# A change to a kernel

A Trainium2 kernel in raw Bass. Each change is traced through the code before it is run; then its result is given, and at the end why.

## The inputs

From the reference program:

~~~python
kernel_name = 'mk_prb_d2_jaxref_r4_fd5a7d'
~~~

The reference program's inputs, by name, type and shape:

~~~text
L0_attn_x: float32 [8, 512, 256]
L0_attn_W_DQ: float32 [128, 16]
L0_attn_W_UQ: float32 [16, 128]
L0_attn_W_DKV: float32 [256, 16]
L0_attn_W_UKV: float32 [32, 256]
L0_attn_W_QR: float32 [64, 16]
L0_attn_W_KR: float32 [64, 16]
L0_attn_W_O: float32 [16, 16]
L0_attn_q_norm_w: float32 [16]
L0_attn_k_norm_w: float32 [16]
L0_ffn_router_weight: float32 [8, 256]
L0_ffn_router_bias: float32 [8]
L0_ffn_gate_up_proj: float32 [8, 1024, 256]
L0_ffn_gate_up_proj_bias: float32 [8, 1024]
L0_ffn_down_proj: float32 [8, 256, 512]
L0_ffn_down_proj_bias: float32 [8, 256]
L1_attn_Wq: float32 [256, 256]
L1_attn_Wk: float32 [256, 256]
L1_attn_Wv: float32 [256, 256]
L1_attn_Wo: float32 [256, 256]
L1_ffn_ln1_w: float32 [256]
L1_ffn_ln2_w: float32 [256]
L1_ffn_Wq: float32 [256, 256]
L1_ffn_Wk: float32 [256, 64]
L1_ffn_Wv: float32 [256, 64]
L1_ffn_Wo: float32 [256, 256]
L1_ffn_Wr: float32 [256, 8]
L1_ffn_Wg: float32 [8, 256, 512]
L1_ffn_Wu: float32 [8, 256, 512]
L1_ffn_Wd: float32 [8, 512, 256]
~~~

## The kernel

This version passes the check below. Parts that the changes do not touch are left out, as marked.

~~~python
from contextlib import ExitStack
import numpy as np
import concourse.bass as bass
from concourse import mybir
P = 128
F32 = mybir.dt.float32
F32R = mybir.dt.float32r
BF16 = mybir.dt.bfloat16
I32 = mybir.dt.int32
ALU = mybir.AluOpType
ACT = mybir.ActivationFunctionType
AX = mybir.AxisListType
RMAX = bass.bass_isa.ReduceOp.max
B, T, D = 8, 512, 256
H, HD = 16, 16
HKV = 4
E, F = 8, 512
NT = T // P
DC = D // P
FC = F // P
NP = H // 2
NTOK = B * T
TS = 256
XR = D + E
BLOCKS = NTOK // TS + 1
PAD_BLOCKS = 16
ROWS = (E * BLOCKS + PAD_BLOCKS) * TS
GU, DN = DC * 2 * F, FC * D
GB = 2 * GU + 16
CHOICES = (4, 2)
TABLE = 80
TILES = (9, 5)
UP_AT = ((range(NP), range(NP)), ((0, 2, 4, 6, 7), (1, 3, 5, 6, 7)))
BURST_AT = ((NP - 1,), ())
SW = 64
SHIFT = 3 * HD
MASKED = -1.0e30
KEPT = 3.0e38
LN_EPS, QK_EPS, RMS_EPS = 1e-5, 1.1920929e-07, 1e-5
ALPHA, LIMIT = 1.702, 7.0
NEWTON = 21
Q_UNITS = []
K_UNITS = []
for _j in range(2):
    Q_UNITS += [[(_j, 3, 0, 512)], [(_j, 2, 0, 384), (_j, 0, 384, 128)], [(_j, 1, 0, 256)]]
    K_UNITS += [[(_j, 0, 0, 512)], [(_j, 3, 0, 128), (_j, 1, 128, 384)], [(_j, 2, 0, 256)]]
NU = len(Q_UNITS)
PT_AT = {0: 0, 2: 512, 3: 768, 1: 896}
PT_W = 1280
class Chain:
    def __init__(self, eng, sem):
        self.eng, self.sem, self.n = eng, sem, 0
    def __call__(self, ins):
        self.n += 1
        ins.then_inc(self.sem, 1)
        self.eng.wait_ge(self.sem, self.n)
class Ring:
    def __init__(self, banks):
        self.banks, self.uses, self.at = banks, [], {}
    def add(self, name, engine):
        self.at[name] = len(self.uses)
        self.uses.append(engine)
    def bank(self, name):
        return self.banks[self.at[name] % len(self.banks)]
    def full(self, name):
        return self.at[name] + 1
    def before(self, name):
        n = self.at[name] - len(self.banks)
        if n < 0:
            return None
        return self.uses[n], self.uses[:n + 1].count(self.uses[n])
def bcast(ap, axis, n):
    shape = list(ap.shape)
    shape.insert(axis, n)
    return ap.unsqueeze(axis).broadcast_to(shape)
def program(nc, dram, outs):
    ctx = ExitStack()
    with ctx:
        build(nc, dram, outs, ctx)
def build(nc, dram, outs, ctx):
    def sb(name, shape, dt=F32, stack=ctx):
        if stack is not ctx:
            name = f"{name}_{nc.next_id()}"
        return stack.enter_context(nc.sbuf_tensor(name, shape, dt))
    out = outs["out"]
    x_rows = dram["x"].rearrange("(b t p) d -> b p t d", p=P, t=NT)
    out_rows = out.rearrange("(b t p) d -> b p t d", p=P, t=NT)
    x1_dram = nc.dram_tensor("x1_scratch", [NTOK, D], F32).ap()
    z_dram = nc.dram_tensor("z_scratch", [NTOK, D], F32).ap()
    xs_dram = nc.dram_tensor("xs_scratch", [ROWS, XR], F32).ap()
    ys_dram = nc.dram_tensor("ys_scratch", [TILES[0] * B * TS, D], F32).ap()
    wu_dram = [nc.dram_tensor(f"wu{i}_scratch", [E, P, GB], F32).ap() for i in range(2)]
    wd_dram = [nc.dram_tensor(f"wd{i}_scratch", [E, P, 2 * DN], F32).ap() for i in range(2)]
    xs_blocks = xs_dram.rearrange("(n t p) d -> n p t d", p=P, t=2)
    ys_blocks = ys_dram.rearrange("(n t p) d -> n p t d", p=P, t=2)
    x1_rows = x1_dram.rearrange("(b t p) d -> b p t d", p=P, t=NT)
    z_rows = z_dram.rearrange("(b t p) d -> b p t d", p=P, t=NT)
    banks = [ctx.enter_context(nc.psum_tensor(f"bank{i}", [P, 512], F32)) for i in range(8)]
    x_banks, gate_bank, up_bank, down_bank = banks[0:2], banks[2], banks[3], banks[4]
    ident = sb("ident", [P, P])
    ident_bf = sb("ident_bf", [P, P], BF16)
    masks_bf = sb("masks_bf", [P, 2, 2, P], BF16)
    causal = sb("causal", [P, P])
    tie = sb("tie", [P, E, E])
    flag = sb("flag", [P, 8])
    minus_half = sb("minus_half", [P, NT])
    flag_all = sb("flag_all", [P, 8])
    upper = sb("upper", [P, P])
    ones = sb("ones", [P, P])
    pick = sb("pick", [P, 4, E])
    first = sb("first", [P, E])
    steps = sb("steps", [P, BLOCKS])
    count = sb("count", [P, TABLE])
    running = sb("running", [P, E])
    base = sb("base", [P, NT, E])
    slots = [sb("slots0", [P, B * NT, 4], I32), sb("slots1", [P, B * NT, 2], I32)]
    table = sb("table", [P, 2, TABLE], I32)
    ends = sb("ends", [P, E], I32)
    flag_int = sb("flag_int", [P, 1], I32)
    acc = sb("acc", [P, B * NT, D])
    V = [sb(f"V{i}", [P, NT, H, HD + 1]) for i in range(2)]
    xT = sb("xT", [P, DC, T])
    stats = [sb(f"stats{i}", [P, 64]) for i in range(2)]
    rt = sb("rt", [P, 8, NT * E])
    def sem_maker():
        made = []
        def new(name):
            s = nc.alloc_semaphore(f"{name}_{nc.next_id()}")
            made.append(s)
            return s
        def done():
            nc.clear_and_free_semaphores(made)
            nc.all_engine_barrier()
        return new, done
    def setup():
        new, done = sem_maker()
        with ExitStack() as st:
            masks = sb("masks", [P, 2, P], F32, st)
            loaded, cast, filled = new("loaded"), new("cast"), new("filled")
            with nc.Block() as block:
                @block.sync
                def _(sp):
                    for to, name in ((ident, "c_ident"), (masks, "c_masks"), (causal, "c_causal"), (tie, "c_tie"), (upper, "c_upper"),
                                     (pick, "c_pick"), (first, "c_first"), (running, "c_first"), (steps, "c_steps"),
                                     (count, "c_count")):
                        sp.dma_start(to[tuple(slice(None) for _ in to.shape)], dram[name]).then_inc(loaded, 16)
                    for b in range(B):
                        sp.dma_start(acc[:, NT * b:NT * (b + 1), :], x_rows[b]).then_inc(loaded, 16)
                    sp.wait_ge(loaded, 16 * (10 + B))
                @block.vector
                def _(dve):
                    for i in range(2):
                        dve.memset(V[i][:, :, :, HD:HD + 1], 1.0).then_inc(filled, 1)
                    dve.memset(flag[:, :], 0.0).then_inc(filled, 1)
                    dve.memset(minus_half[:, :], -0.5).then_inc(filled, 1)
                    dve.memset(ones[:, :], 1.0).then_inc(filled, 1)
                    dve.wait_ge(loaded, 16 * (10 + B))
                    dve.tensor_copy(ident_bf[:, :], ident[:, :]).then_inc(cast, 1)
                    dve.tensor_copy(masks_bf[:, :, :, :], bcast(masks[:, :, :], 2, 2)).then_inc(cast, 1)
                    dve.wait_ge(cast, 2)
                    dve.wait_ge(filled, 5)
            done()
    def fold(weights):
        new, done = sem_maker()
        with ExitStack() as st:
            dq = sb("f_dq", [P, P], F32, st)
            uq = sb("f_uq", [P, HD], F32, st)
            dkv = sb("f_dkv", [P, 2, P], F32, st)
            ukv = sb("f_ukv", [P, 2, 2 * HD], F32, st)
            kr = sb("f_kr", [64, P], F32, st)
            qr = sb("f_qr", [64, HD], F32, st)
            wo = sb("f_wo", [HD, HD], F32, st)
            av = sb("f_av", [HD, P], F32, st)
            four = sb("f_four", [P, 4, HD], F32, st)
            bm = sb("f_bm", [P, 8], F32, st)
            loaded, products, copied, value = new("loaded"), new("products"), new("copied"), new("value")
            ps, pv = banks[0], banks[1]
            with nc.Block() as block:
                @block.sync
                def _(sp):
                    for to, name in ((dq, "dq"), (uq, "uq"), (dkv, "dkv"), (ukv, "ukv"), (kr, "kr"),
                                     (qr, "qr"), (wo, "wo"), (bm, "c_block")):
                        sp.dma_start(to[tuple(slice(None) for _ in to.shape)], dram[name]).then_inc(loaded, 16)
                @block.tensor
                def _(pe):
                    pe.wait_ge(loaded, 16 * 8)
                    pe.matmul(ps[:, 0:16], dq[:, :], uq[:, :], start=True, stop=True)
                    for c in range(2):
                        pe.matmul(ps[:, 16:32], dkv[:, c, :], ukv[:, c, 0:HD], start=(c == 0), stop=(c == 1))
                    pe.matmul(ps[:, 32:48], kr[:, :], qr[:, :], start=True, stop=True)
                    for c in range(2):
                        mm = pe.matmul(pv[0:HD, 0:P], ukv[:, c, HD:2 * HD], dkv[:, c, :],
                                       start=(c == 0), stop=(c == 1))
                    mm.then_inc(products, 1)
                    pe.wait_ge(value, 1)
                    pe.matmul(ps[:, 48:64], av[:, :], wo[:, :], start=True, stop=True).then_inc(products, 1)
                @block.vector
                def _(dve):
                    dve.wait_ge(products, 1)
                    dve.tensor_copy(av[:, :], pv[0:HD, 0:P]).then_inc(value, 1)
                    dve.wait_ge(products, 2)
                    dve.tensor_copy(four[:, :, :], ps[:, 0:64].rearrange("p (m o) -> p m o", m=4)).then_inc(copied, 1)
                    dve.wait_ge(copied, 1)
                    for m in range(4):
                        dve.tensor_tensor(weights[:, m, :].rearrange("p (h o) -> p h o", o=HD),
                                          bcast(four[:, m, :], 1, 8), bcast(bm[:, :], 2, HD),
                                          ALU.mult).then_inc(copied, 1)
                    dve.wait_ge(copied, 5)
            done()
    def choose(dve, chain, lg, big, k, sel_ready, lg_ready):
        cmp = [big[:, n, :].rearrange("p (t i j) -> p t i j", t=NT, i=E) for n in range(2)]
        other, own = bcast(lg, 2, E), bcast(lg, 3, E)
        dve.tensor_tensor(cmp[0], other, own, ALU.is_gt).then_inc(chain.sem, 1)
        chain.n += 1
        chain(dve.tensor_tensor(cmp[1], other, own, ALU.is_equal))
        chain(dve.tensor_tensor(big[:, 1, :].rearrange("p (t n) -> p t n", t=NT),
                                big[:, 1, :].rearrange("p (t n) -> p t n", t=NT),
                                bcast(tie[:, :, :].rearrange("p i j -> p (i j)"), 1, NT), ALU.mult))
        chain(dve.tensor_tensor(big[:, 0, :], big[:, 0, :], big[:, 1, :], ALU.add))
        chain(dve.tensor_reduce(rt[:, 1, :], big[:, 0, :].rearrange("p (n j) -> p n j", j=E), AX.X, ALU.add))
        dve.tensor_scalar(rt[:, 2, :], rt[:, 1, :], float(k), None, ALU.is_lt).then_inc(sel_ready, 1)
        chain(dve.reduce_max(rt[:, 3, 0:NT], lg, AX.X))
        dve.tensor_tensor(rt[:, 4, :].rearrange("p (t e) -> p t e", e=E), lg, bcast(rt[:, 3, 0:NT], 2, E),
                          ALU.subtract).then_inc(lg_ready, 1)
    def weigh(dve, chain, comb_ready):
        chain(dve.tensor_tensor(rt[:, 5, :], rt[:, 5, :], rt[:, 2, :], ALU.mult))
        chain(dve.reduce_sum(rt[:, 3, 8:8 + NT], rt[:, 5, :].rearrange("p (t e) -> p t e", e=E), AX.X))
        chain(dve.reciprocal(rt[:, 3, 16:16 + NT], rt[:, 3, 8:8 + NT]))
        dve.tensor_tensor(rt[:, 6, :].rearrange("p (t e) -> p t e", e=E),
                          rt[:, 5, :].rearrange("p (t e) -> p t e", e=E),
                          bcast(rt[:, 3, 16:16 + NT], 2, E), ALU.mult).then_inc(comb_ready, 1)
    def place(dve, chain, bank, big, k, to, rank_used, slot_ready):
        before = bank[:, 64:96].rearrange("p (t e) -> p t e", e=E)
        total = bank[:, 96:128].rearrange("p (t e) -> p t e", e=E)
        chain(dve.tensor_copy(base[:, 0, :], running[:, :]))
        for t in range(1, NT):
            chain(dve.tensor_tensor(base[:, t, :], base[:, t - 1, :], total[:, t - 1, :], ALU.add))
        chain(dve.tensor_tensor(running[:, :], base[:, NT - 1, :], total[:, NT - 1, :], ALU.add))
        dve.tensor_tensor(base[:, :, :], before, base[:, :, :], ALU.add).then_inc(rank_used[0], 1)
        dve.wait_ge(*rank_used)
        chosen = big[:, 0, 0:NT * k * E].rearrange("p (t k e) -> p t k e", t=NT, k=k)
        chain(dve.tensor_tensor(chosen, bcast(rt[:, 1, :].rearrange("p (t e) -> p t e", e=E), 2, k),
                                bcast(pick[:, 0:k, :], 1, NT), ALU.is_equal))
        chain(dve.tensor_tensor(chosen, chosen, bcast(base[:, :, :], 2, k), ALU.mult))
        chain(dve.tensor_reduce(big[:, 1, 0:NT * k], big[:, 0, 0:NT * k * E].rearrange("p (n e) -> p n e", e=E), AX.X,
                                ALU.add))
        dve.tensor_copy(to, big[:, 1, 0:NT * k].rearrange("p (t k) -> p t k", t=NT)).then_inc(slot_ready, 1)
    def route_first():
        new, done = sem_maker()
        with ExitStack() as st:
            wr, rb, db = sb("wr", [P, DC, E], F32, st), sb("rb", [P, E], F32, st), sb("db", [E, D], F32, st)
            cT, big = sb("cT", [E, T], F32, st), sb("big", [P, 2, NT * E * E], F32, st)
            rows = [sb(f"rows{i}", [P, NT, XR], F32, st) for i in range(4)]
# ... lines 254 to 260 left out
            loaded, padded = new("loaded"), new("padded")
# ... lines 262 to 273 left out
            with nc.Block() as block:
                @block.sync
                def _(sp):
                    for to, name in ((wr, "wr0"), (rb, "rb0"), (db, "db0")):
                        sp.dma_start(to[tuple(slice(None) for _ in to.shape)], dram[name]).then_inc(loaded, 16)
                    sp.dma_start(extra[:, :, 0:8], dram["gub"]).then_inc(loaded, 16)
                    sp.dma_start(extra[:, :, 8:16], dram["c_hot"]).then_inc(loaded, 16)
# ... lines 281 to 306 left out
                def _(pool):
# ... lines 308 to 313 left out
                    for b in range(B):
                        if b + 2 < B:
# ... lines 316 to 319 left out
                        for t in range(NT):
                            for k in range(CHOICES[0]):
                                at = bass.IndirectOffsetOnAxis(slots[0][:, NT * b + t, k:k + 1], 0)
                                pool.indirect_dma_start(xs_dram, at, rows[b % 4][:, t, :], None).then_inc(scattered[b % 4], 16)
                    for i in range(4):
                        pool.wait_ge(scattered[i], 16 * NT * CHOICES[0] * (B // 4))
                @block.scalar
                def _(act):
# ... lines 328 to 334 left out
                    for b in range(B):
                        if b + 1 < B:
# ... lines 337 to 348 left out
                def _(dve):
                    chain = Chain(dve, step)
                    dve.memset(empty[:, :, :], 0.0).then_inc(cleared, 1)
                    dve.wait_ge(loaded, 16 * 5)
# ... lines 353 to 365 left out
                    def rows_of(b):
# ... lines 367 to 370 left out
                        for t in range(NT):
                            dve.tensor_scalar(rows[b % 4][:, t, 0:D], acc[:, NT * b + t, :], small[:, 8 + 2 * t:9 + 2 * t],
                                              small[:, 4 + t:5 + t], ALU.subtract, ALU.mult).then_inc(xn_ready, 1)
# ... lines 374 to 377 left out
                    for b in range(B):
# ... lines 379 to 381 left out
                        dve.tensor_tensor(lg, bank[:, 0:NT * E].rearrange("p (t e) -> p t e", e=E),
                                          bcast(rb[:, :], 1, NT), ALU.add).then_inc(lg_taken, 1)
                        dve.wait_ge(lg_taken, b + 1)
                        choose(dve, chain, lg, big, CHOICES[0], sel_ready, lg_ready)
                        if b + 2 < B:
# ... lines 387 to 390 left out
                        dve.tensor_scalar(rows[b % 4][:, :, D:XR], rt[:, 6, :].rearrange("p (t e) -> p t e", e=E), 0.5, None,
                                          ALU.mult).then_inc(w_ready, 1)
# ... lines 393 to 395 left out
                        if b + 2 < B:
# ... lines 397 to 410 left out
                def _(pe):
                    pe.wait_ge(loaded, 16 * 5)
                    def logits(b):
# ... lines 414 to 416 left out
                        for c in range(DC):
                            for t in range(NT):
                                mm = pe.transpose(banks[2 * (b % 2) + c][:, P * t:P * (t + 1)],
                                                  rows[b % 4][:, t, P * c:P * (c + 1)], ident[:, :])
# ... lines 421 to 430 left out
                    for b in range(B):
                        if b + 1 < B:
# ... lines 433 to 435 left out
                        pe.matmul(banks[4 + b % 2][:, 64:96], upper[:, :], rt[:, 2, :], start=True, stop=True)
# ... lines 437 to 441 left out
                        for t in range(NT):
                            mm = pe.transpose(banks[6][0:E, P * t:P * (t + 1)], rt[:, 6, E * t:E * (t + 1)], ident[:, :])
# ... lines 444 to 452 left out
    def tabulate(layer, more=()):
        new, done = sem_maker()
        with ExitStack() as st:
# ... lines 456 to 462 left out
            own = slots[layer][:, 0:B * NT, :].rearrange("p n k -> p (n k)")
            at = sb("at", [P, 2, B * NT * k], F32, st)
            beyond = sb("beyond", [P, B * NT * k, E], F32, st)
            move = sb("move", [P, 2, E], F32, st)
            step, tabled, cleared, padded = new("step"), new("tabled"), new("cleared"), new("padded")
            with nc.Block() as block:
                @block.vector
                def _(dve):
# ... lines 471 to 474 left out
                    chain(dve.tensor_tensor(over[:, :, :], bcast(n[:, 0, :], 2, BLOCKS), bcast(steps[:, :], 1, E), ALU.is_gt))
                    chain(dve.tensor_reduce(n[:, 1, :], over[:, :, :], AX.X, ALU.add))
                    chain(dve.tensor_tensor(below[:, :, :], tie[:, :, :], bcast(n[:, 1, :], 1, E), ALU.mult))
                    chain(dve.tensor_reduce(n[:, 2, :], below[:, :, :], AX.X, ALU.add))
                    chain(dve.tensor_tensor(n[:, 3, :], n[:, 2, :], n[:, 1, :], ALU.add))
                    chain(dve.tensor_tensor(past[:, :, :], bcast(count[:, :], 2, E), bcast(n[:, 3, :], 1, TABLE), ALU.is_ge))
                    chain(dve.tensor_reduce(which[:, 0, :], past[:, :, :], AX.X, ALU.add))
                    chain(dve.tensor_tensor(past[:, :, :], past[:, :, :], bcast(n[:, 3, :], 1, TABLE), ALU.mult))
                    chain(dve.reduce_max(which[:, 1, :], past[:, :, :], AX.X))
                    chain(dve.tensor_tensor(which[:, 2, :], count[:, :], which[:, 1, :], ALU.subtract))
                    chain(dve.scalar_tensor_tensor(which[:, 2, :], which[:, 0, :], float(BLOCKS), which[:, 2, :], ALU.mult,
# ... lines 486 to 491 left out
                    chain(dve.scalar_tensor_tensor(move[:, 0, :], n[:, 2, :], float(TS), first[:, :], ALU.mult, ALU.subtract))
                    chain(dve.tensor_copy(move[:, 1, :], move[:, 0, :]))
                    chain(dve.tensor_tensor(move[:, 1, 1:E], move[:, 0, 1:E], move[:, 0, 0:E - 1], ALU.subtract))
                    chain(dve.tensor_tensor(beyond[:, :, :], bcast(at[:, 0, :], 2, E), bcast(first[:, :], 1, B * NT * k), ALU.is_ge))
                    chain(dve.tensor_tensor(beyond[:, :, :], beyond[:, :, :], bcast(move[:, 1, :], 1, B * NT * k), ALU.mult))
# ... lines 497 to 510 left out
    def stage(its, kind, moe, mem, general=False):
# ... lines 512 to 548 left out
        pt_ready = new("pt_ready")
# ... lines 550 to 570 left out
        with block as block:
            @block.tensor
            def _(pe):
# ... lines 574 to 579 left out
                def turn(name, who, blocks):
                    bank = take(name, who)
                    for n, b in enumerate(blocks):
                        mm = pe.transpose(bank[:, P * n:P * (n + 1)], b, ident[:, :])
# ... lines 584 to 690 left out
                def outputs(G):
                    n, p = divmod(G, NP)
                    if moe:
                        pe.wait_ge(pt_ready, 4 * (G + 1))
# ... lines 695 to 738 left out
                def ranks(n):
                    pe.wait_ge(sel_ready, n + 1)
                    bank = take(f"K{n}", "dve")
                    pe.matmul(bank[:, 64:96], upper[:, :], rt[:, 2, :], start=True, stop=True)
# ... lines 743 to 896 left out
                    if n + 2 < nb and p == 6:
                        load_rows(n + 2)
                    if spm and n and p == 2:
                        store_z(n - 1)
                        load_residual(n)
                    if gqa and p == 5:
                        store_parts(n)
                        if n + 1 < nb:
                            load_parts(n + 1)
                if spm:
                    store_z(nb - 1)
                    sp.wait_ge(z_stored, 16 * nb)
                if moe:
                    for i in range(2):
                        sp.wait_ge(y_out[i], 16 * len(range(i, tiles, 2)))
                if gqa:
                    for i in range(3):
                        sp.wait_ge(x1_saved[i], 16 * len(range(i, nb, 3)))
                    sp.wait_ge(parts_out, 64 * nb)
            @block.gpsimd
            def _(pool):
                chain = Chain(pool, pool_step)
                def low(g):
                    s, m = g // 2, g % 2
                    pool.wait_ge(ah_ready, g + 1)
                    pool.tensor_tensor(mem["al"][s % 2][:, m, :], mem["t"][g % 2][:, :],
                                       mem["ah"][s % 2][:, m, :].bitcast(F32), ALU.subtract).then_inc(al_ready, 1)
                def experts(G, q):
                    for what, s, i in plan[G][q]:
                        if what == "up":
                            low(2 * s + i)
                def stack(G):
                    n, p = divmod(G, NP)
                    if p == 0:
                        if spm:
                            pool.wait_ge(x_act, counts(X, f"proj{n}.{NT - 1}b"))
                        else:
                            pool.wait_ge(qk_ready, 2 * n + 1 if mla else 2 * (NT + 1) * (n + 1))
                    if p == 2 and mla:
                        pool.wait_ge(qk_ready, 2 * n + 2)
                    if G >= 1:
                        pool.wait_ge(x_full, X.full(f"Tk{G - 1}"))
                    if G >= 2:
                        pool.wait_ge(x_full, X.full(f"Ta{G - 2}"))
                    qs, ks, rows = mem["qst"][G % 2], mem["kst"], qk[n % 2]
                    q = rows[:, :, 0, 2 * HD * p:2 * HD * (p + 1)].rearrange("p t (j d) -> p t j d", j=2)
                    if gqa:
                        g = p // (NP // HKV)
                        k = bcast(rows[:, :, 1, HD * g:HD * (g + 1)], 2, 2)
                    else:
                        k = rows[:, :, 1, 2 * HD * p:2 * HD * (p + 1)].rearrange("p t (j d) -> p t j d", j=2)
                    pool.tensor_copy(qs[:, :, :, 0:HD].bitcast(F32R), q).then_inc(pool_step, 1)
                    pool.tensor_copy(ks[:, :, :, 0:HD].bitcast(F32R), k).then_inc(pool_step, 1)
                    chain.n += 2
                    pool.wait_ge(pool_step, chain.n)
                    pool.tensor_tensor(qs[:, :, :, HD:2 * HD], q, qs[:, :, :, 0:HD], ALU.subtract).then_inc(pool_step, 1)
                    pool.tensor_tensor(ks[:, :, :, 2 * HD:3 * HD], k, ks[:, :, :, 0:HD], ALU.subtract).then_inc(pool_step, 1)
                    pool.tensor_copy(qs[:, :, :, 2 * HD:3 * HD], qs[:, :, :, 0:HD]).then_inc(pool_step, 1)
                    pool.memset(qs[:, :, :, SHIFT:SHIFT + 2], 0.0).then_inc(pool_step, 1)
                    chain.n += 4
                    pool.wait_ge(pool_step, chain.n)
                    pool.tensor_copy(ks[:, :, :, HD:2 * HD], ks[:, :, :, 0:HD]).then_inc(stack_ready, 1)
                def clear(G):
# ... lines 960 to 968 stand in the diff
                    pool.tensor_tensor(small[:, 4:8], small[:, 0:4], minus_half[:, 0:NT], ALU.pow).then_inc(std_ready, 1)
                def row_rms(n):
                    small = stats[n % 2]
                    pool.wait_ge(ms_ready, n + 1)
                    pool.tensor_tensor(small[:, 20:24], small[:, 16:20], minus_half[:, 0:NT], ALU.pow).then_inc(rms_ready, 1)
                def hidden_rms(n):
                    small = stats[n % 2]
                    pool.wait_ge(hms_ready, n + 1)
                    pool.tensor_tensor(small[:, 28:32], small[:, 36:40], minus_half[:, 0:NT], ALU.pow).then_inc(hstd_ready, 1)
                def head_rms(n):
                    pool.wait_ge(qk_ms, 2 * (n + 1))
                    pool.tensor_tensor(mem["qkn"][:, :], mem["qkn"][:, :],
                                       minus_half[:, 0:1].broadcast_to([P, NT * 2 * H]), ALU.pow).then_inc(qk_std, 1)
                def gather(n, k):
                    if n or k:
                        pool.wait_ge(gathered, 16 * NT * (CHOICES[0] * n + k))
                    for t in range(NT):
                        at = bass.IndirectOffsetOnAxis(slots[0][:, NT * n + t, k:k + 1], 0)
                        pool.indirect_dma_start(acc[:, NT * n + t, :], None, ys_dram, at,
                                                compute_op=ALU.add).then_inc(gathered, 16)
                def scatter(n, t):
                    if t == 0:
                        pool.wait_ge(w_ready, n + 1)
                        pool.wait_ge(slot_ready, n + 1)
                        pool.wait_ge(hn_ready, NT * (n + 1))
                    for k in range(CHOICES[1]):
                        where = bass.IndirectOffsetOnAxis(slots[1][:, NT * n + t, k:k + 1], 0)
                        pool.indirect_dma_start(xs_dram, where, mem["xw"][:, t, :], None).then_inc(moved, 16)
                if gqa:
                    for k in range(CHOICES[0]):
                        gather(0, k)
                row_std(0)
                if gqa:
                    row_rms(0)
                    gather(1, 0)
                    gather(1, 1)
                if mla:
                    head_rms(0)
                stack(0)
                stack(1)
                if gqa:
                    gather(1, 2)
                    gather(1, 3)
                for G in range(steps):
                    n, p = divmod(G, NP)
                    nxt = n + 1 < nb
                    if moe:
                        experts(G, 0)
                    if G + 2 < steps:
                        stack(G + 2)
                    if nxt and p == 0:
                        row_std(n + 1)
                        if gqa:
                            row_rms(n + 1)
                    if moe:
                        clear(G)
                        experts(G, 1)
                        if mla and nxt and p == 5:
                            head_rms(n + 1)
                        for q in range(2, 5):
                            experts(G, q)
                    if gqa:
                        if n and p == 3:
# ... lines 1032 to 1045 left out
            def _(act):
# ... lines 1047 to 1098 left out
                def take_projected(n, t):
                    scale, rows, v_to = 1.0 / 4.0, qk[n % 2], V[n % 2]
                    if t == 0 and n >= 2:
                        act.wait_ge(stack_ready, NP * (n - 1))
                    if mla:
                        for c, part in enumerate("ab"):
# ... lines 1105 to 1107 left out
                            act.activation(rows[:, t, :, P * c:P * (c + 1)],
# ... lines 1109 to 1115 left out
                    act.activation(rows[:, t, 0, :], a[:, 0:D], ACT.Copy, scale=scale).then_inc(proj_ready, 1)
                    if spm:
                        act.activation(rows[:, t, 1, :], a[:, D:2 * D], ACT.Copy).then_inc(x_act, 1)
# ... lines 1119 to 1122 left out
                    else:
                        act.activation(rows[:, t, 1, 0:64], a[:, D:D + 64], ACT.Copy).then_inc(proj_ready, 1)
# ... lines 1125 to 1133 left out
                def probabilities(G, units):
                    if G >= 1:
                        act.wait_ge(x_full, X.full(f"O{G - 1}"))
                    for u in units:
# ... lines 1138 to 1141 left out
                        to, frm = mem["pt"][:, j, first:first + width], bank[:, 0:width]
                        act.activation(to, frm, ACT.Relu if spm else ACT.Exp).then_inc(s_act, 1)
# ... lines 1144 to 1230 left out
            def _(dve):
                chain = Chain(dve, dve_step)
                late = []
                def pick_weight(s):
# ... lines 1235 to 1238 left out
                    dve.tensor_tensor(mem["wtmp"][:, :, :], mem["xs"][s % 2][:, :, D:XR], bcast(hot, 1, 2),
                                      ALU.mult).then_inc(wsel_step, 1)
# ... lines 1241 to 1267 left out
                def multiply(g):
                    t = mem["t"][g % 2]
                    if layer == 0:
                        dve.wait_ge(th_ready, g + 1)
                        chain(dve.scalar_tensor_tensor(mem["gc"][:, :], mem["th"][:, :], 1.0, mem["gc"][:, :],
                                                       ALU.add, ALU.mult))
                        dve.wait_ge(u_used, g + 1)
                        dve.scalar_tensor_tensor(t[:, :], t[:, :], 1.0 - LIMIT, mem["gc"][:, :],
                                                 ALU.max, ALU.mult).then_inc(a_ready, 1)
                    else:
# ... lines 1278 to 1281 left out
                        dve.tensor_tensor(t[:, :], (mem["gc"], mem["th"])[g % 2][:, :], up_bank[:, :],
                                          ALU.mult).then_inc(a_ready, 1)
# ... lines 1284 to 1316 left out
                def normalize(n):
# ... lines 1318 to 1320 left out
                    if not gqa:
                        for t in range(NT):
                            dve.tensor_scalar(xb[0][:, t, :], xb[0][:, t, :], small[:, 8 + 2 * t:9 + 2 * t],
                                              small[:, 4 + t:5 + t], ALU.subtract, ALU.mult).then_inc(xn_ready, 1)
                        return
                    chain(dve.tensor_tensor(small[:, 16:20], small[:, 4:8], small[:, 4:8], ALU.mult))
                    chain(dve.tensor_tensor(small[:, 16:20], small[:, 16:20], mean_var[:, :, 1], ALU.mult))
                    dve.tensor_scalar(small[:, 16:20], small[:, 16:20], RMS_EPS, None, ALU.add).then_inc(ms_ready, 1)
                    for t in range(NT):
                        dve.tensor_scalar(xb[n % 3][:, t, :], acc[:, NT * n + t, :], small[:, 8 + 2 * t:9 + 2 * t],
                                          small[:, 4 + t:5 + t], ALU.subtract, ALU.mult).then_inc(dve_step, 1)
                    chain.n += NT
                def normalize_again(n):
                    small = stats[n % 2]
                    dve.wait_ge(rms_ready, n + 1)
                    chain(dve.tensor_tensor(small[:, 24:28], small[:, 20:24], small[:, 4:8], ALU.mult))
                    if n:
                        dve.wait_ge(x_full, X.full(f"Tx{n - 1}.1"))
                    for t in range(NT):
                        dve.tensor_scalar(mem["hrow"][:, t, :], acc[:, NT * n + t, :], small[:, 8 + 2 * t:9 + 2 * t],
                                          small[:, 24 + t:25 + t], ALU.subtract, ALU.mult).then_inc(xn_ready, 1)
                def head_squares(n, t):
                    flat, rows = mem["sq"][:, :], qk[n % 2]
                    dve.wait_ge(proj_ready, 2 * (NT * n + t + 1))
                    chain(dve.tensor_tensor(flat[:, 0:2 * D].rearrange("p (m o) -> p m o", m=2), rows[:, t, 0:2, :],
                                            rows[:, t, 0:2, :], ALU.mult))
                    chain(dve.tensor_reduce(mem["qkn"][:, 2 * H * t:2 * H * (t + 1)],
                                            flat[:, 0:2 * D].rearrange("p (h o) -> p h o", o=HD), AX.X, ALU.add))
                def head_means(n):
                    r = mem["qkn"][:, :].rearrange("p (t m h) -> p t m h", t=NT, m=2)
                    for m, by in ((0, 16.0), (1, 1.0)):
                        dve.tensor_scalar(r[:, :, m, :], r[:, :, m, :], by / HD, by * QK_EPS, ALU.mult,
                                          ALU.add).then_inc(qk_ms, 1)
                def norm_heads(n, heads):
                    rows = qk[n % 2]
# ... lines 1356 to 1358 left out
                    v = [rows[:, :, m, cols].rearrange("p t (h o) -> p t h o", o=HD) for m in range(2)]
                    for m in range(2):
                        dve.tensor_tensor(v[m], v[m], bcast(r[:, :, m, heads], 3, HD), ALU.mult).then_inc(dve_step, 1)
                    chain.n += 2
                    dve.wait_ge(dve_step, chain.n)
                    for m in range(2):
                        w = bcast(bcast(mem["qkw"][:, m, :], 1, NT), 2, heads.stop - heads.start)
                        dve.tensor_tensor(v[m], v[m], w, ALU.mult).then_inc(dve_step, 1)
                    chain.n += 2
                    dve.wait_ge(dve_step, chain.n)
                    dve.tensor_tensor(rows[:, :, 1, cols], rows[:, :, 1, cols], rows[:, :, 2, cols],
                                      ALU.add).then_inc(qk_ready, 1)
                def rotate(n, t):
# ... lines 1372 to 1383 left out
                    dve.tensor_tensor(tmp[0], v[1], bcast(sn, 2, heads), ALU.mult).then_inc(dve_step, 1)
                    dve.tensor_tensor(tmp[1], v[0], bcast(sn, 2, heads), ALU.mult).then_inc(dve_step, 1)
# ... lines 1386 to 1388 left out
                    chain(dve.tensor_tensor(flat_v, flat_v, bcast(cs, 2, 2 * heads), ALU.mult))
# ... lines 1390 to 1411 left out
                def shift(G):
# ... lines 1413 to 1416 left out
                    if not spm:
                        chain(dve.tensor_scalar(st[:, 1, :], st[:, 0, :], -1.0, None, ALU.mult))
                    else:
# ... lines 1420 to 1422 left out
                        chain(dve.tensor_tensor_scan(top[:, 2, :, :].rearrange("p r k -> p (r k)"),
                                                     mem["keep"][:, 0, :], rel, 0.0, ALU.mult, ALU.add))
                        chain(dve.tensor_tensor(top[:, 3, :, :].rearrange("p r k -> p (r k)"), rel,
                                                mem["keep"][:, 1, :], ALU.mult))
# ... lines 1427 to 1430 left out
                        chain(dve.tensor_tensor(top[:, 3, :, :], top[:, 1, :, :], top[:, 4, :, :], ALU.mult))
                        chain(dve.tensor_reduce(st[:, 3, :], top[:, 3, :, :], AX.X, ALU.add))
                        chain(dve.reciprocal(st[:, 4, :], st[:, 2, :]))
                        chain(dve.scalar_tensor_tensor(st[:, 5, :], st[:, 3, :], -1.0, st[:, 4, :], ALU.add, ALU.mult))
                        chain(dve.scalar_tensor_tensor(st[:, 1, :], st[:, 5, :], -1.0, z[:, :, 0], ALU.mult, ALU.subtract))
# ... lines 1436 to 1442 left out
                def newton(G, kept, st):
                    with dve.Fori(0, NEWTON):
# ... lines 1445 to 1455 left out
                        dve.scalar_tensor_tensor(st[:, 5, :], st[:, 2, :], -1.0, st[:, 4, :], ALU.add, ALU.mult)
# ... lines 1457 to 1461 left out
                def heads_out(G):
# ... lines 1463 to 1465 left out
                    to = ctxt[n % 2][:, :, 2 * HD * p:2 * HD * (p + 1)].rearrange("p t (j d) -> p t j d", j=2)
                    if spm:
                        dve.tensor_copy(to[:, 0, :, :], o[:, 0, :, 0, 0:HD]).then_inc(dve_step, 1)
                        dve.tensor_copy(to[:, 1:NT, :, :], o[:, 1:NT, :, 0, 0:HD]).then_inc(dve_step, 1)
                        chain.n += 2
                        dve.wait_ge(dve_step, chain.n)
                        dve.tensor_tensor(to[:, 1:NT, :, :], to[:, 1:NT, :, :], o[:, 1:NT, :, 1, 0:HD],
                                          ALU.add).then_inc(x_dve, 1)
                        dve.wait_ge(x_dve, counts(X, f"N{G}"))
                    else:
# ... lines 1476 to 1482 left out
                        ins = dve.tensor_tensor(to, both[:, :, :, 0:HD], bcast(rec, 3, HD), ALU.mult)
# ... lines 1484 to 1507 left out
                def hidden_mean(n):
                    small = stats[n % 2]
                    dve.wait_ge(sq_ready, NT * (n + 1))
                    dve.tensor_scalar(small[:, 36:40], small[:, 32:36], 1.0 / D, RMS_EPS, ALU.mult,
                                      ALU.add).then_inc(hms_ready, 1)
                def hidden_rows(n):
# ... lines 1514 to 1517 left out
                    for t in range(NT):
                        dve.scalar_tensor_tensor(mem["xw"][:, t, 0:D], acc[:, NT * n + t, :], small[:, 28 + t:29 + t],
                                                 mem["ln2"][:, :], ALU.mult, ALU.mult).then_inc(hn_ready, 1)
# ... lines 1521 to 1634 left out
    def load(pairs, fills=()):
        new, done = sem_maker()
        loaded, filled = new("loaded"), new("filled")
        with nc.Block() as block:
            @block.sync
            def _(sp):
                for to, frm in pairs:
                    sp.dma_start(to, frm).then_inc(loaded, 16)
                sp.wait_ge(loaded, 16 * len(pairs))
            @block.vector
            def _(dve):
                for to, value in fills:
                    dve.memset(to, value).then_inc(filled, 1)
# ... lines 1648 to 1699 left out
    with ExitStack() as st:
# ... lines 1701 to 1707 left out
        stage(range(B), "mla", True, mem)
    with ExitStack() as st:
# ... lines 1710 to 1720 left out
        stage(range(B), "gqa", False, mem)
    tabulate(1)
    with ExitStack() as st:
# ... lines 1724 to 1728 left out
        stage(range(B), "spm", True, mem)
# ... lines 1730 to 1744 left out
    with nc.If(found > 0):
        nc.all_engine_barrier()
        with ExitStack() as st:
            mem, pairs, fills = attention_buffers(st, "spm")
            mem.update({"w": sb("w_gen", [P, DC, 3 * D], F32, st), "wo": sb("wo_gen", [P, DC, D], F32, st),
                        "junk": sb("junk", [P, 512], F32, st), "zero": sb("zero", [P, 512], F32, st)})
            pairs += [(mem["w"][:, :, :], dram["w_spm"]), (mem["wo"][:, :, :], dram["wo_spm"])]
            fills.append((mem["zero"][:, :], 0.0))
            load(pairs, fills)
            with nc.Fori(0, B) as it:
                stage([it], "spm", False, mem, general=True)
        nc.all_engine_barrier()
    nc.end_ifs()
    new, done = sem_maker()
    stored, clipped, summed = new("stored"), new("clipped"), new("summed")
    loaded = [new(f"loaded{b}") for b in range(B)]
    gathered = [new(f"gathered{b}") for b in range(B)]
    with ExitStack() as st:
        z = sb("z", [P, B * NT, D], F32, st)
        with nc.Block() as block:
            @block.sync
            def _(sp):
                for b in range(B):
                    sp.dma_start(z[:, NT * b:NT * (b + 1), :], z_rows[b]).then_inc(loaded[b], 16)
                for b in range(B):
                    sp.wait_ge(summed, b + 1)
                    sp.dma_start(out_rows[b], z[:, NT * b:NT * (b + 1), :]).then_inc(stored, 16)
                sp.wait_ge(stored, 16 * B)
            @block.gpsimd
            def _(pool):
                for k in range(CHOICES[1]):
                    for b in range(B):
                        if k:
                            pool.wait_ge(gathered[b], 16 * NT * k)
                        for t in range(NT):
                            n = NT * b + t
                            at = bass.IndirectOffsetOnAxis(slots[1][:, n, k:k + 1], 0)
                            pool.indirect_dma_start(acc[:, n, :], None, ys_dram, at,
                                                    compute_op=ALU.add).then_inc(gathered[b], 16)
            @block.vector
            def _(dve):
                for b in range(B):
                    tiles = slice(NT * b, NT * (b + 1))
                    dve.wait_ge(gathered[b], 16 * NT * CHOICES[1])
                    dve.tensor_scalar(acc[:, tiles, :], acc[:, tiles, :], 100.0, -100.0, ALU.min,
                                      ALU.max).then_inc(clipped, 1)
                    dve.wait_ge(clipped, b + 1)
                    dve.wait_ge(loaded[b], 16)
                    dve.tensor_tensor(z[:, tiles, :], z[:, tiles, :], acc[:, tiles, :], ALU.add).then_inc(summed, 1)
    done()
def kernel(**inputs):
    import concourse.bacc as bacc
    from concourse.bass_utils import run_bass_kernel_spmd
    a = {k: np.asarray(v) for k, v in inputs.items()}
    def chunks(w):
        return np.ascontiguousarray(w.reshape(-1, P, w.shape[-1]).transpose(1, 0, 2))
    def experts(w):
        return np.ascontiguousarray(w.reshape(E, -1, P, w.shape[-1]).transpose(0, 2, 1, 3).reshape(E, P, -1))
    def everywhere(v):
        return np.ascontiguousarray(np.broadcast_to(v, (P,) + v.shape))
    f4 = np.float32
    rows = np.arange(P)
    mask = np.where(rows[None, :] > rows[:, None], f4(MASKED), f4(0))
    freqs = np.arange(T, dtype=f4)[:, None] * (f4(1) / f4(10000.0) ** (np.arange(0, HD, 2, dtype=f4) / f4(HD)))
    rope = np.stack([np.cos(freqs), np.sin(freqs)], 1).astype(f4)
    data = {
        "x": a["L0_attn_x"].reshape(NTOK, D),
        "c_ident": np.eye(P, dtype=f4),
        "c_masks": np.stack([mask, mask.T], 1),
        "c_causal": np.where(rows[None, :] >= rows[:, None], f4(KEPT), f4(0)),
        "c_tie": everywhere(np.tril(np.ones((E, E), f4), -1)),
        "c_upper": np.triu(np.ones((P, P), f4), 1),
        "c_pick": everywhere(np.repeat(np.arange(4, dtype=f4)[:, None], E, 1)),
        "c_first": everywhere(np.arange(E, dtype=f4) * f4(BLOCKS * TS)),
        "c_steps": everywhere(np.arange(BLOCKS, dtype=f4) * f4(TS)),
        "c_count": everywhere(np.arange(TABLE, dtype=f4)),
        "c_hot": everywhere(np.eye(E, dtype=f4)),
        "c_block": (rows[:, None] // HD == np.arange(8)[None, :]).astype(f4),
        "c_keep": everywhere(np.stack([np.tile(np.r_[f4(0), np.ones(7, f4)], 8), np.tile(np.arange(1, 9, dtype=f4), 8)])),
        "c_rope": np.ascontiguousarray(rope.reshape(NT, P, 2, HD // 2).transpose(1, 0, 2, 3)),
        "dq": np.tile(a["L0_attn_W_DQ"], (1, 8)),
        "uq": a["L0_attn_W_UQ"].T,
        "dkv": chunks(np.tile(a["L0_attn_W_DKV"], (1, 8))),
        "ukv": chunks(a["L0_attn_W_UKV"].T),
        "kr": np.tile(a["L0_attn_W_KR"], (1, 8)),
        "qr": a["L0_attn_W_QR"],
        "wo": a["L0_attn_W_O"].T,
        "qkw": everywhere(np.stack([a["L0_attn_q_norm_w"], a["L0_attn_k_norm_w"]])),
        "wr0": chunks(a["L0_ffn_router_weight"].T),
        "rb0": everywhere(a["L0_ffn_router_bias"]),
        "gub": a["L0_ffn_gate_up_proj_bias"].reshape(E, 2 * FC, P).transpose(2, 0, 1),
        "db0": a["L0_ffn_down_proj_bias"],
        "gu0": experts(a["L0_ffn_gate_up_proj"].transpose(0, 2, 1)),
        "dn0": experts(a["L0_ffn_down_proj"].transpose(0, 2, 1)),
        "w_gqa": chunks(np.concatenate([a["L1_ffn_Wq"], a["L1_ffn_Wk"], a["L1_ffn_Wv"]], 1)),
        "wo_gqa": chunks(a["L1_ffn_Wo"]),
        "ln": a["L1_ffn_ln1_w"].reshape(DC, P).T,
        "ln2": everywhere(a["L1_ffn_ln2_w"]),
        "wr1": chunks(a["L1_ffn_Wr"]),
        "gu1": experts(np.concatenate([a["L1_ffn_Wg"], a["L1_ffn_Wu"]], 2)),
        "dn1": experts(a["L1_ffn_Wd"]),
        "w_spm": chunks(np.concatenate([a["L1_attn_Wq"].T, a["L1_attn_Wk"].T, a["L1_attn_Wv"].T], 1)),
        "wo_spm": chunks(a["L1_attn_Wo"].T),
    }
    nc = bacc.Bacc("TRN2", target_bir_lowering=False, num_devices=1, dynamic_dma_scratch_size=4096)
    data = {f"in_{k}": np.ascontiguousarray(v) for k, v in data.items()}
    dram = {k[3:]: nc.dram_tensor(k, list(v.shape), mybir.dt.from_np(v.dtype), kind="ExternalInput").ap()
            for k, v in data.items()}
    outs = {"out": nc.dram_tensor("out", [NTOK, D], F32, kind="ExternalOutput").ap()}
    program(nc, dram, outs)
    r = run_bass_kernel_spmd(nc, [data], core_ids=[0])
    return r.results[0]["out"].reshape(B, T, D)
~~~

## The check

Each version is built for the chip and then run in the instruction-level simulator with its race detector on. The run must end, and the outputs must be finite and agree with the reference within bounds. A version can fail by a data race, a semaphore race, a deadlock, NaN or inf, wrong values, a read of memory that it has not written, or a refusal by the build. The simulator fills memory that was never written with NaN and refuses most reads of bytes that still belong to an earlier tile.

## Change 1, to the kernel above

~~~diff
--- before.py
+++ after.py
@@ -960,9 +960,9 @@
                     for j in range(2):
                         pool.wait_ge(s_act, counts(S, ("k", G, 3 * j + 2)))
                         blocks = mem["pt"][:, j, 0:1024].rearrange("p (n q) -> p n q", n=2)[:, :, 0:P]
-                        pool.affine_select(out=blocks, in_=blocks, pattern=[[0, 2], [1, P]], compare_op=ALU.is_ge, fill=0.0, base=0, channel_multiplier=-1).then_inc(pt_ready, 1)
+                        pool.tensor_tensor(blocks.bitcast(I32), blocks.bitcast(I32), bcast(causal[:, :].bitcast(I32), 1, 2), ALU.mult).then_inc(pt_ready, 1)
                         blocks = mem["pt"][:, j, 768:1024].rearrange("p (n q) -> p n q", n=2)
-                        pool.affine_select(out=blocks, in_=blocks, pattern=[[0, 2], [1, P]], compare_op=ALU.is_ge, fill=0.0, base=0, channel_multiplier=-1).then_inc(pt_ready, 1)
+                        pool.tensor_tensor(blocks.bitcast(I32), blocks.bitcast(I32), bcast(causal[:, :].bitcast(I32), 1, 2), ALU.mult).then_inc(pt_ready, 1)
                 def row_std(n):
                     small = stats[n % 2]
                     pool.wait_ge(var_ready, n + 1)
~~~

### Trace

1. The diff has two hunk lines, both in `clear(G)` on gpsimd.
- Line one: `affine_select` over `mem["pt"][:, j, 0:1024]`, viewed as two 128-wide blocks at columns 0 and 512, becomes `tensor_tensor(... .bitcast(I32), ... causal bitcast I32 ..., ALU.mult)`.
- Line two: the same replacement for columns 768:1024, two 128-wide blocks at 768 and 896.
- Both still increment `pt_ready` by 1. The new operand is `causal`, [P, P] F32, broadcast to [P, 2, P]. No PSUM bank is touched.

2. Are the semaphore counts intact? Per G, two j times two instructions give 4 increments. `outputs` waits `pt_ready, 4 * (G + 1)`: 4 for G=0, 8 for G=1. The wait on `s_act` before the first instruction of each j is unchanged. Counts match.

3. Who writes `causal`? `setup` does, by `sp.dma_start(to..., dram[name])` with ("causal", "c_causal"). SP then waits `loaded, 16 * (10 + B)` = 288: ten constants and eight x loads, all counted. The vector stream waits for the same number, and the block ends with `done()` and its all-engine barrier. The bytes are ready before any stage, and no later writer of `causal` is printed. There is no race and no unwritten read here.

4. Shapes and regions. `causal` becomes [128, 2, 128] after `bcast(..., 1, 2)`, and each block view is [128, 2, 128]. With `PT_AT = {0: 0, 2: 512, 3: 768, 1: 896}`, starts 0, 512, 768 and 896 are the four diagonal blocks, all inside `PT_W` = 1280. The operands are in SBUF, which gpsimd may access, and in-place use is elementwise on the same partition, so each Q7 core reads only its own 16 partitions. The dtype of `mem["pt"]` is in omitted lines; a 4-byte element makes the views agree. Whether the builder objects to an I32 write of data that a matmul reads cannot be settled from the printed lines.

5. Is the mask orientation right? `affine_select` keeps where `q - partition >= 0`. `c_causal` is nonzero where `rows[None, :] >= rows[:, None]`, column at or above partition. The kept triangle is the same, and the dropped triangle is integer 0, whose product is 0. The dropped half is correct.

6. Is the kept half preserved? A multiply preserves it only if the factor is one. The constant is `KEPT = 3.0e38`, not 1, and it is read as I32 bits. 3.0e38 lies between 2^127 and 2^128, so its biased exponent is 254; its pattern is about 0x7F61xxxx, near 2.137e9 as an integer. An MLA probability is `ACT.Exp` of a score: 1.0 is 0x3F800000 = 1065353216, and 0.5 is 0x3F000000. The integer product for 1.0 is about 2.3e18, far beyond 2^31. The kept values are destroyed.

7. What bits result? The Trainium skill (GPSIMD reference) states that exact wrapping 32-bit arithmetic is for add, while the ordinary elementwise path computes in fp32; it does not say how an overflowing conversion to int32 ends. The cases:
- Saturation gives 0x7FFFFFFF, a NaN pattern when read as float.
- Conversion to the minimum integer gives 0x80000000, which is -0.0.
- Wrapping modulo 2^32 gives scattered patterns. An all-ones exponent occurs in about 1 of 256 arbitrary values. A diagonal block has 128·129/2 = 8256 kept entries, so some NaN or huge values are expected.

8. Does the -0.0 case stay finite? Query 0 sees only key 0, which is in diagonal block 0. All queries 0 to 127 have their only keys there. V carries a ones column (`V[i][:, :, :, HD:HD + 1]` set to 1.0), so the softmax denominator for these rows is the sum of kept probabilities, now zero. `heads_out` multiplies by `rec`; its computation is left out, but a reciprocal of zero gives inf, and 0 times inf is NaN. Thus this case also leads to non-finite values.

9. First trip: G=0, j=0 of `stage(range(B), "mla", True, mem)` already meets it. Middle and last G repeat it. The second hunk line does the same to blocks 3 and 1. For `spm`, Relu zeros stay 0, yet positive entries are corrupted too. A NaN in attention output reaches the residual, the row statistics and the expert routing.

10. Forecast: ordering, counts and regions hold; the arithmetic fails on every schedule. Every conversion rule considered brings NaN or inf, first in the MLA stage. A build refusal over the integer view, or finite wrong values, remains less likely.

Verdict before the run: it produces NaN or inf (chance of passing: 3 in 100).

### Result

The version produced NaN or inf.

~~~text
NonfiniteError: pt_1925 has 31 nan elements, 0.04730224609375%
~~~

## Trying a fix

Steps 6 and 7 found it: the integer product with KEPT's bits scrambles kept probabilities. The 31 NaN elements of pt_1925, 0.0473% of 65536, fit step 7's scattered patterns. The table needs fp32 ALU.min in both instructions: positive values stay below 3.0e38, and dropped ones meet 0.

~~~diff
--- before.py
+++ after.py
@@ -961,7 +961,7 @@
                         pool.wait_ge(s_act, counts(S, ("k", G, 3 * j + 2)))
                         blocks = mem["pt"][:, j, 0:1024].rearrange("p (n q) -> p n q", n=2)[:, :, 0:P]
-                        pool.tensor_tensor(blocks.bitcast(I32), blocks.bitcast(I32), bcast(causal[:, :].bitcast(I32), 1, 2), ALU.mult).then_inc(pt_ready, 1)
+                        pool.tensor_tensor(blocks, blocks.bitcast(F32), bcast(causal[:, :], 1, 2), ALU.min).then_inc(pt_ready, 1)
                         blocks = mem["pt"][:, j, 768:1024].rearrange("p (n q) -> p n q", n=2)
-                        pool.tensor_tensor(blocks.bitcast(I32), blocks.bitcast(I32), bcast(causal[:, :].bitcast(I32), 1, 2), ALU.mult).then_inc(pt_ready, 1)
+                        pool.tensor_tensor(blocks, blocks.bitcast(F32), bcast(causal[:, :], 1, 2), ALU.min).then_inc(pt_ready, 1)
                 def row_std(n):
                     small = stats[n % 2]
~~~

Exp and Relu outputs are nonnegative, so the fp32 minimum returns each kept value unchanged and 0 below the diagonal, even where a dropped exponential overflowed. The output keeps the dtype of mem["pt"], as affine_select did. Instructions, regions and pt_ready counts are unchanged. The remaining risk is a build refusal of min or of the dtype mix on gpsimd, which seems small. Chance of passing: 90 in 100.

The patched version was refused by the build.

~~~text
AssertionError: tensor_tensor on nc.gpsimd: min with in0 dt.float32, in1 dt.float32 and out dt.float32 has no Pool-engine datapath: with a floating-point out the Pool engine runs only pow, or add, subtract and mult on floating-point inputs (neuron-cc: NCC_IBIR766 "the Pool engine only supports pow/add/subtract/mult for float TensorTensor", or NCC_IXCG966 / NCC_IXCG083 when in0 is a 32- or 64-bit integer); use nc.vector.tensor_tensor
  line 1708, in build: stage(range(B), "mla", True, mem)
  line 916, in stage: @block.gpsimd
  line 1024, in _: clear(G)
  line 963, in clear: pool.tensor_tensor(blocks, blocks.bitcast(F32), bcast(causal[:, :], 1, 2), ALU.min).then_inc(pt_ready, 1)
~~~

### A second try, on top of the first

The run never reached the arithmetic: the first patch fell short in its operation. The assertion at line 963, in clear, says that gpsimd has no min with a float32 output, only pow, add, subtract and mult; the integer product stays the first fault. A float mult needs factors one and zero, but causal holds KEPT = 3.0e38. The table upper, from np.triu(..., 1), holds 1.0 where column > partition and is loaded in setup. A block column q is kept where q >= partition, that is q + 1 > partition, so columns 0:127 take upper columns 1:128. Column 127 is kept on all 128 partitions and needs no instruction. Changing KEPT instead could break a reader in left-out lines, and a new table would take SBUF space. Both calls need the same cure.

~~~diff
--- before.py
+++ after.py
@@ -960,8 +960,8 @@
                     for j in range(2):
                         pool.wait_ge(s_act, counts(S, ("k", G, 3 * j + 2)))
-                        blocks = mem["pt"][:, j, 0:1024].rearrange("p (n q) -> p n q", n=2)[:, :, 0:P]
-                        pool.tensor_tensor(blocks, blocks.bitcast(F32), bcast(causal[:, :], 1, 2), ALU.min).then_inc(pt_ready, 1)
-                        blocks = mem["pt"][:, j, 768:1024].rearrange("p (n q) -> p n q", n=2)
-                        pool.tensor_tensor(blocks, blocks.bitcast(F32), bcast(causal[:, :], 1, 2), ALU.min).then_inc(pt_ready, 1)
+                        blocks = mem["pt"][:, j, 0:1024].rearrange("p (n q) -> p n q", n=2)[:, :, 0:P - 1]
+                        pool.tensor_tensor(blocks, blocks, bcast(upper[:, 1:P], 1, 2), ALU.mult).then_inc(pt_ready, 1)
+                        blocks = mem["pt"][:, j, 768:1024].rearrange("p (n q) -> p n q", n=2)[:, :, 0:P - 1]
+                        pool.tensor_tensor(blocks, blocks, bcast(upper[:, 1:P], 1, 2), ALU.mult).then_inc(pt_ready, 1)
                 def row_std(n):
                     small = stats[n % 2]
~~~

Float mult is among the operations that the message allows. Factors 1.0 and 0.0 keep or clear each finite value exactly, and the shifted window includes the diagonal. Four pt_ready increments per G remain, and no space is added. The new risk is a dropped exponential that overflowed: infinity times zero gives NaN, where affine_select wrote 0. Scores that large seem unlikely. Chance of passing: 90 in 100.

The patched version passed the check.

The run confirms that multiplying by 1.0 and 0.0 from the shifted `upper` passes the check; the patched version was not run on a chip. It cures the fault and keeps a table product on gpsimd in both calls, giving up `causal`, the integer views and `affine_select`'s 0 where a dropped exponential is infinite. That scores stay below that size rests on left-out lines. Neither hunk was tested alone.

## Why change 1 failed

The code decides the case: a masking product returns nonzero kept values only if the factor is the number one in the arithmetic that the operation uses, and the bit pattern of `KEPT` read as I32 is about 2.137e9. Before the change, `affine_select` passed kept elements through without any factor. A chip would be harmed too: neither wrapping nor fp32 arithmetic returns the kept probabilities. What a chip would write was not run.

The trace in hindsight. The forecast was right, and step 6 decided it. Its sentence "A multiply preserves it only if the factor is one" holds for nonzero kept values; a kept 0 survives this product, as step 9 uses for Relu zeros. The verdict does not depend on that exception.

Step 7 left three conversion outcomes open. The NaN count fits its "about 1 of 256" case, with 8256/256 about 32 for one diagonal block, and speaks against saturation, which would have made nearly every kept entry NaN. That the checked view holds one such block, and that the simulator wraps this product, is inferred. The -0.0 route of step 8 did not show and leaned on the left-out computation of `rec`. Step 4's doubts are settled: the integer views passed the build, and the refusal in the first try reports float32 operands. The first try misjudged that refusal as a small risk; the patched version uses an operation that its message allows. The counts of 288, 4 per G and 8256 hold.

To carry over. When a select is replaced by arithmetic on bitcast integer views, compute the bit pattern of the mask constant and check that the operation returns kept values unchanged; a large float that could serve as a bound is not a multiplicative one. Check too that the engine offers the operation for that dtype.
